# A change to a kernel

A Trainium2 kernel in raw Bass. Each change is traced through the code before it is run; then its result is given, and at the end why.

## The inputs

From the reference program:

~~~python
kernel_name = 'mk_metaformer_d2_conv_nchw128_r4_ab1854'
~~~

The reference program's inputs, by name, type and shape:

~~~text
x: float32 [2, 32, 64, 64]
L0_conv_e0b0c1: float32 [32, 32, 3, 3]
L0_conv_e0b0c2: float32 [32, 32, 3, 3]
L0_conv_e0b1c1: float32 [32, 32, 3, 3]
L0_conv_e0b1c2: float32 [32, 32, 3, 3]
L0_conv_e1b0c1: float32 [32, 32, 3, 3]
L0_conv_e1b0c2: float32 [32, 32, 3, 3]
L0_conv_e1b0ds: float32 [32, 32, 1, 1]
L0_conv_e1b1c1: float32 [32, 32, 3, 3]
L0_conv_e1b1c2: float32 [32, 32, 3, 3]
L0_conv_e2b0c1: float32 [32, 32, 3, 3]
L0_conv_e2b0c2: float32 [32, 32, 3, 3]
L0_conv_e2b0ds: float32 [32, 32, 1, 1]
L0_conv_e2b1c1: float32 [32, 32, 3, 3]
L0_conv_e2b1c2: float32 [32, 32, 3, 3]
L0_conv_dec0w: float32 [32, 32, 2, 2]
L0_conv_dec1w: float32 [32, 32, 2, 2]
L0_ffn_gate_w: float32 [16, 32]
L0_ffn_gate_b: float32 [16]
L0_ffn_weight1: float32 [16, 33, 128]
L0_ffn_weight2: float32 [16, 129, 32]
L1_conv_Wv: float32 [32, 32]
L1_conv_bv: float32 [32]
L1_conv_Wom: float32 [32, 108]
L1_conv_bom: float32 [108]
L1_conv_Wo: float32 [32, 32]
L1_conv_gamma: float32 [32]
L1_conv_beta: float32 [32]
L1_conv_Wc: float32 [32, 32]
L1_ffn_gate_w: float32 [16, 32]
L1_ffn_gate_b: float32 [16]
L1_ffn_weight1: float32 [16, 33, 128]
L1_ffn_weight2: float32 [16, 129, 32]
~~~

## The kernel

This version passes the check below. Parts that the changes do not touch are left out, as marked.

~~~python
import itertools
from contextlib import ExitStack
import numpy as np
import concourse.bass as bass
from concourse import mybir
F32 = mybir.dt.float32
I32 = mybir.dt.int32
ALU = mybir.AluOpType
ACT = mybir.ActivationFunctionType
AX_X = mybir.AxisListType.X
NI, C, HW = 2, 32, 64
R = 4
NY = HW // R
COLS = NI * NY * HW
BANK = 512
# ... lines 16 to 20 left out
G, K, CG = 4, 9, 8
SHIFT0 = -65
NSHIFT = 130
SPAN = 8
# ... lines 25 to 30 stand in the diff
VROWS = HW + SPAN - 1
VN = VROWS * CG
PY = TOP_SHIFT + VROWS
PX = TOP_SHIFT + 6 + 1 + HW
# ... lines 35 to 41 stand in the diff
S1 = ["e0b0c1", "e0b0c2", "e0b1c1", "e0b1c2", "e1b0c2", "e1b1c1", "e1b1c2", "e2b0c2", "e2b1c1", "e2b1c2"]
S2 = ["e1b0c1", "e2b0c1"]
DS = ["e1b0ds", "e2b0ds"]
# ... lines 45 to 47 left out
def columns(*sizes):
    at, out = 0, {}
    for name, n in sizes:
        out[name] = (at, at + n)
        at += n
    return out, at
# ... lines 54 to 60 stand in the diff
def constants():
    t = np.zeros((128, NCONST), np.float32)
    def put(name, a):
        lo, hi = CONST[name]
        t[:a.shape[0], lo:hi] = a
# ... lines 66 to 82 left out
    put("half", np.tile(np.eye(2).reshape(1, 4), (128, 1)))
    put("eps6", np.full((128, 1), 1e-6))
    put("eps5", np.full((128, 1), 1e-5))
    put("stack", p[:, None] % 64 == np.arange(64)[None])
    put("ones", np.ones((128, 128)))
    steps = SHIFT0 + np.arange(NSTEPS)
# ... lines 89 to 112 stand in the diff
        def sb(name, shape, dt=F32):
            return ctx.enter_context(nc.sbuf_tensor(name, shape, dt))
        def sem(name):
            return ctx.enter_context(nc.semaphore(name))
        planes = nc.dram_tensor("planes", [NI * G * PLANE], F32, kind="Internal").ap()
        X = sb("X", [128, COLS])
        cst = sb("cst", [128, NCST])
        Wo_bd = sb("Wo_bd", [128, 128])
        Wc_bd = sb("Wc_bd", [128, 128])
# ... lines 122 to 136 stand in the diff
            lo, hi = CONST[name]
            return cst[0:parts, lo:hi]
        ident = const("ident")
# ... lines 140 to 180 left out
        HY = SPAN * SLOTS * HW
        hy = area(8960, 2 * HY)
        ax = area(19200, 4 * SLOTS * HW).rearrange("p (b j t) -> p b j t", b=2, j=2)
        SHT = U
# ... lines 185 to 206 stand in the diff
        psA = ctx.enter_context(nc.psum_tensor("psA", [128, COLS], F32))
        psW = ctx.enter_context(nc.psum_tensor("psW", [128, 2, BANK], F32))
        T0 = ctx.enter_context(nc.psum_tensor("T0", [128, BANK], F32))
        T1 = ctx.enter_context(nc.psum_tensor("T1", [128, BANK], F32))
        x_in, ln_cst_in, cst_in, raw_in, small_in = [sem("x_in0"), sem("x_in1")], sem("ln_cst_in"), sem("cst_in"), sem("raw_in"), sem("small_in")
        ffn_in = sem("ffn_in")
# ... lines 213 to 228 left out
        f_pt, f_pts, f_pool, f_own, f_sum, f_rep = (sem("f_pt"), sem("f_pts"), sem("f_pool"), sem("f_own"),
                                                    sem("f_sum"), sem("f_rep"))
        f_spread, f_bd, f_h, f_hb, f_ht = sem("f_spread"), sem("f_bd"), sem("f_h"), sem("f_hb"), sem("f_ht")
        f_gelu, f_o, f_ob, f_ot, f_obs, f_y = (sem("f_gelu"), sem("f_o"), sem("f_ob"), sem("f_ot"), sem("f_obs"),
                                               sem("f_y"))
        f_one = sem("f_one")
# ... lines 235 to 241 stand in the diff
        v_loaded = [sem("v_loaded0"), sem("v_loaded1")]
        p_ready, w_sum, w_zeroed, m_ready, acc_sum, pe_turn = (sem("p_ready"), sem("w_sum"), sem("w_zeroed"),
                                                               sem("m_ready"), sem("acc_sum"), sem("pe_turn"))
        act_turn, dve_turn, sp_turn = sem("act_turn"), sem("dve_turn"), sem("sp_turn")
        d_smp, d_turn, d_val, d_wo, d_st, d_agg, d_mean, d_dev, d_varm = (
            sem("d_smp"), sem("d_turn"), sem("d_val"), sem("d_wo"), sem("d_st"), sem("d_agg"), sem("d_mean"), sem("d_dev"),
# ... lines 248 to 256 left out
        def windows(t, n, y0, ny, step=1, dx=0, w=None):
# ... lines 258 to 261 left out
        CONVS = [("e0b0c1", A[0], A[1], None, None, 64), ("e0b0c2", A[1], A[2], A[0], None, 64),
# ... lines 263 to 267 left out
        CHUNKS, FIRST_CHUNK = [], []
# ... lines 269 to 274 left out
        def psum_view(j):
            i, n, y0, ny = CHUNKS[j]
# ... lines 277 to 286 left out
        block = ctx.enter_context(nc.Block())
# ... lines 288 to 294 stand in the diff
            return psA[:, 1024 * b:1024 * b + 1024].rearrange("p (n s y) -> p n s y", n=NI, s=SPAN)
        def acc_bank(g):
            return ln_bank(g)[:, 0:BANK]
        def offsets(axis, g):
            return OM[:, (axis * G + g) * K:(axis * G + g + 1) * K, :].rearrange("p k y -> p (k y)")
        def hold(eng, value, lo, hi, reg=None, at_least=None, at_most=None):
            reg = reg or eng.alloc_register(f"held{next(held)}")
            if at_most is None and at_least is None:
                eng.reg_mov(reg, value)
                return eng.snap(reg, min_val=lo, max_val=hi)
            raw_value = scratch_of(eng)
            eng.reg_mov(raw_value, value)
            if at_most is not None:
                eng.reg_alu(reg if at_least is None else raw_value, eng.snap(raw_value), at_most, op=ALU.min)
            if at_least is not None:
                eng.reg_alu(reg, eng.snap(raw_value), at_least, op=ALU.max)
            return eng.snap(reg, min_val=lo, max_val=hi)
# ... lines 312 to 317 left out
        def registers(eng, *names):
            regs = {}
            for name in names:
                regs[name] = eng.alloc_register(name)
                eng.reg_mov(regs[name], 0)
            return regs
# ... lines 324 to 330 left out
        def spans(eng, ylo, yhi):
            tall = hold(eng, yhi - ylo + SPAN, SPAN, NSHIFT + SPAN, at_least=SPAN)
            return hold(eng, tall >> 3, 1, MAX_SPANS, at_most=MAX_SPANS)
# ... lines 334 to 352 stand in the diff
                return g, own[0], hold(eng, own[1] + ic * SPAN + SPAN, 0, TOP_SHIFT, reg=regs["next_y"], at_most=TOP_SHIFT), ic + 1
            return (hold(eng, more * -1 + (g + 1), g, g + 1, reg=regs["next_g"]),
                    hold(eng, more * (own[0] - after[0]) + after[0], 0, TOP_SHIFT, reg=regs["next_x"]),
                    hold(eng, more * (own[1] + ic * SPAN + SPAN - after[1]) + after[1], 0, TOP_SHIFT, reg=regs["next_y"],
                         at_most=TOP_SHIFT), None)
# ... lines 358 to 370 left out
        def dcn_sync(sp, l, regs):
# ... lines 372 to 385 left out
            def load_rows(b, g, x, y):
                for j in range(2):
                    src = bass.AP(planes.tensor, g * PLANE + x * PROW + y * CG + j * PROW,
# ... lines 389 to 403 stand in the diff
                m, nc_ = turns(sp, xlo, xhi), spans(sp, ylo, yhi)
                with sp.Fori(0, nc_) as ic:
                    y = hold(sp, ylo + ic * SPAN, 0, TOP_SHIFT, at_most=TOP_SHIFT)
# ... lines 407 to 411 left out
                    ng, nx, ny, _ = following(sp, regs, g, ic, nc_, (xlo, ylo), after)
# ... lines 413 to 418 stand in the diff
            for n in range(NI):
                for r in range(R):
                    src = bass.AP(x.tensor, n * C * HW * HW + r * HW, [[HW * HW, C], [R * HW, NY], [1, HW]])
                    sp.dma_start(X[32 * r:32 * r + 32, n * 1024:(n + 1) * 1024].rearrange(
                        "p (y x) -> p y x", x=HW), src).then_inc(x_in[n], 16)
            sp.dma_start(cst[:, FIRST_CONST:], consts[:, FIRST_CONST:NCST]).then_inc(cst_in, 16)
            sp.wait_ge(biases_zero, 1)
            for r in range(R):
                rows = slice(32 * r, 32 * r + 32)
                sp.dma_start(Wcat[rows], wcat).then_inc(small_in, 16)
                sp.dma_start(biases[32 * r:32 * r + 2], bias_rows.rearrange("h (t j) -> h t j", t=3)).then_inc(small_in, 16)
                sp.dma_start(wraw[rows, 0, :], wo).then_inc(small_in, 16)
                sp.dma_start(wraw[rows, 1, :], wct).then_inc(small_in, 16)
            sp.dma_start(tap_lut[:, :], tap_table).then_inc(small_in, 16)
# ... lines 433 to 439 stand in the diff
            for q in range(NQ):
                sp.wait_ge(x_upd, 3 * NQ + q + 1)
                n, half = divmod(q, 2)
# ... lines 443 to 449 left out
        def _(pool):
# ... lines 451 to 472 left out
            for ro in range(2):
                rows = slice(64 * ro, 64 * ro + 32)
# ... lines 475 to 525 left out
        def ln_bank(q):
            return [psW[:, 0], psW[:, 1], T0, T1][q]
# ... lines 528 to 552 left out
        def ln_dve(dve, i, src, ready, dst, after=None):
# ... lines 554 to 637 left out
        BOTTOM = ((slice(0, 32), 0), (slice(32, 64), 1), (slice(64, 96), 1), (slice(96, 128), 1))
# ... lines 639 to 884 left out
        def om_out(i, r):
            y0, ny = OM_GROUPS[i]
            rows = slice(R * y0 + r, R * (y0 + ny - 1) + r + 1, R)
# ... lines 888 to 890 left out
        def dcn_pe(pe, l, regs):
# ... lines 892 to 894 left out
            for i, (y0, ny) in enumerate(OM_GROUPS):
# ... lines 896 to 903 left out
                for r in range(R):
                    rows = slice(32 * r, 32 * r + 32)
                    pe.matmul(om_bank(i, r)[:, 0:140 * ny], const("ones")[rows],
                              biases[rows, 0:ny, :].rearrange("p t j -> p (t j)"), start=True, stop=False,
                              skip_group_check=True, tile_position=(32 * r, 0))
                for t in range(ny):
                    for r in range(R):
                        rows = slice(32 * r, 32 * r + 32)
# ... lines 912 to 923 left out
            clear(acc_bank(3))
            pe.wait_ge(d_spread, 2 * (l + 1))
            pe.matmul(ln_bank(1)[:, 0:144], const("ones", 72), spread_in.rearrange("p h j -> p (h j)"), start=True, stop=True,
# ... lines 927 to 989 stand in the diff
                if b % 4 == 3:
                    mm.then_inc(d_turn, 1)
            pe.wait_ge(d_val, NQ * (l + 1))
            for q in range(NQ):
                pe.matmul(bank(psA, q), Wo_bd[:, :], bank(VAL, q), start=True, stop=True).then_inc(d_wo, 1)
# ... lines 995 to 1008 left out
        def dcn_act(act, l, regs):
# ... lines 1010 to 1019 left out
            def hats(dst, src, at, done):
# ... lines 1021 to 1025 left out
                if done is not ax_ready:
                    act.sem_inc(act_turn, 1)
                act.activation(dst, dst, ACT.Relu, bias=1.0, scale=-1.0).then_inc(done, 1)
            def pair_hats(b, g, x):
                hats(ax[:, b, :, 0:TAPS], planes_of[:, bass.ds(g * TAPS, TAPS)], x, ax_ready)
            def row_hats(to, g, y, s0, n, done):
# ... lines 1032 to 1039 stand in the diff
                    .then_inc(w_zeroed, 1)
            group = [group_range(act, g) for g in range(G)]
            to = hold(act, (act.snap(regs["spans"]) & 1) * HY, 0, HY)
            pair_hats(0, 0, group[0][0])
# ... lines 1044 to 1050 stand in the diff
                m, nc_ = turns(act, xlo, xhi), spans(act, ylo, yhi)
                with act.Fori(0, nc_) as ic:
# ... lines 1053 to 1066 stand in the diff
            act.wait_ge(acc_sum, act.snap(regs["steps"]) + LEAD)
# ... lines 1068 to 1073 stand in the diff
                act.activation(dst, src, ACT.Copy).then_inc(d_val, 1)
            act.wait_ge(d_varm, l + 1)
            act.wait_ge(d_dev, 3 * l + 3)
            act.activation(small[:, 11:12], T1[:, 0:1], ACT.Sqrt, bias=const("eps5")).then_inc(d_std, 1)
# ... lines 1078 to 1085 left out
        def dcn_dve(dve, l, regs):
# ... lines 1087 to 1115 left out
            def step(ins):
                ins.then_inc(d_cmp, 1)
                own[0] += 1
            def settle():
                dve.wait_ge(d_cmp, OWN_STEPS * l + own[0])
# ... lines 1121 to 1129 left out
                step(dve.tensor_scalar(step_cmp[:, h], const("steps", 72)[:, NSTEPS * h:NSTEPS * (h + 1)],
                                       extreme[0:72, h:h + 1], None, ALU.is_le))
# ... lines 1132 to 1145 left out
                ins = dve.tensor_copy(ends_of[:, h], v[0:1].rearrange("p (a g) -> p a g", a=2))
            ins.then_inc(d_rng, 1)
# ... lines 1148 to 1183 stand in the diff
                h = hy[:, bass.ds(to + k * (HY // 4), HY // 4)].rearrange("p (s t) -> p s t", s=2)[:, :, 0:TAPS]
                dve.wait_ge(first_hats, 4 * l + k + 1)
                ins = dve.tensor_tensor(h, h, masks.rearrange("p (s t) -> p s t", s=1).broadcast_to([128, 2, TAPS]), ALU.mult)
            step(ins)
            settle()
# ... lines 1189 to 1251 stand in the diff
            dve.wait_ge(acc_sum, dve.snap(regs["steps"]) + LEAD)
# ... lines 1253 to 1258 stand in the diff
                dve.tensor_copy(dst, src).then_inc(d_val, 1)
            for q in range(NQ):
                dve.wait_ge(d_wo, NQ * l + q + 1)
                dve.bn_stats(stats[:, q, :], bank(psA, q)).then_inc(d_st, 1)
# ... lines 1263 to 1279 left out
            if l == 1:
                for q in range(NQ):
                    dve.wait_ge(d_bn, NQ + q + 1)
                    dve.tensor_tensor(rows_of(Zt, q), rows_of(Zt, q), block_rows(SHT, q), ALU.add).then_inc(d_zs, 1)
                for q in range(NQ):
                    dve.wait_ge(d_wc, q + 1)
                    dve.tensor_tensor(bank(X, q), bank(X, q), bank(psA, q), ALU.add).then_inc(x_upd, 1)
        LN_FOR = [(0, x_loaded, "eps6"), (1, x_updated(0), "eps5"), (2, x_updated(1), "eps6"),
                  (3, x_updated(2), "eps5")]
# ... lines 1289 to 1295 stand in the diff
            ln_pe(pe, 1, X, x_updated(0))
# ... lines 1297 to 1301 left out
            ffn_pe(pe, 1)
# ... lines 1303 to 1309 stand in the diff
            act.wait_ge(cst_in, 16)
# ... lines 1311 to 1317 left out
        @block.vector
# ... lines 1319 to 1326 stand in the diff
                dve.memset(bot[:, :, 0:nb, 0:w:w - 1], 0.0).then_inc(borders, 1)
# ... lines 1328 to 1340 left out
def prepare(inputs):
# ... lines 1342 to 1345 left out
    ds = np.stack([a("L0_conv_" + n)[:, :, 0, 0] for n in DS]).transpose(2, 0, 1).reshape(C, 64)
# ... lines 1347 to 1349 left out
    def planes(t):
        n = t.shape[0]
        off = t[:, :, 0:18].reshape(n, G, 3, 3, 2).transpose(0, 4, 1, 3, 2)
        mask = t[:, :, 18:27].reshape(n, 1, G, 3, 3).transpose(0, 1, 2, 4, 3)
        return np.concatenate([off, mask], axis=1).reshape(n, 108)
# ... lines 1355 to 1357 left out
    arrays = {
# ... lines 1359 to 1372 left out
        "bias_rows": np.stack([np.tile(bias, 3), np.tile(tap, 3)]),
# ... lines 1374 to 1386 left out
~~~

## The check

Each version is built for the chip and then run in the instruction-level simulator with its race detector on. The run must end, and the outputs must be finite and agree with the reference within bounds. A version can fail by a data race, a semaphore race, a deadlock, NaN or inf, wrong values, a read of memory that it has not written, or a refusal by the build. The simulator fills memory that was never written with NaN and refuses most reads of bytes that still belong to an earlier tile. The race detector takes semaphore waits and drains, with what follows from them, as order. Queue order serves between TensorE's matmuls and transposes, except in the row-tile case below; on another engine it does not order a compute instruction's write after an earlier compute instruction's read, whatever the distance. It also counts as data races, when nothing orders them, two engines on one PSUM bank and 32-partition quadrant, reads included; two matmuls from different row tiles of one tiling mode into one bank and quadrant; and two Pool instructions in which different Q7 cores both read or both write the same 16 partitions, the cores being counted from each operand's start partition. A wait on an engine's compute instruction covers its earlier compute instructions. Most reads of SBUF or PSUM bytes last written under another tensor's name are refused, padding included.

## Change 1, to the kernel above

~~~diff
--- before.py
+++ after.py
@@ -25,6 +25,7 @@
 MAX_SPANS = (NSHIFT + SPAN - 1) // SPAN
 MAX_PAIRS = NSHIFT // 2 + 1
 MIN_TURNS = 2
+NWORD = MAX_PAIRS * G * MAX_SPANS
 TOP_SHIFT = NSHIFT - 1
 SLOTS = K + 1
 TAPS = K * HW
@@ -35,7 +36,7 @@
 PROW = PY * CG
 PLANE = PX * PROW
 NSTEPS = NSHIFT - 1
-LEAD = 2
+LEAD = 4
 ZERO_REPEATS = 16
 ZERO = NI * G * PLANE // (128 * ZERO_REPEATS)
 BN_S = float(1.0 / np.sqrt(1.0 + 0.001))
@@ -54,7 +55,7 @@
 CONST, NCONST = columns(
     ("ident", 128), ("chan_mean", 128), ("chan_mean4", 4), ("eps6", 1), ("eps5", 1), ("row_mean", 128), ("same_expert", 128), ("to_expert", 32),
     ("from_expert", 128), ("quarter", 4), ("parity", 2), ("rowsel", 4), ("colsel", 4), ("half", 4),
-    ("stack", 64), ("ones", 128), ("steps", 2 * NSTEPS), ("shift", NSHIFT + 14), ("unit", 4), ("bit", K),
+    ("stack", 64), ("ones", 128), ("steps", 2 * NSTEPS), ("shift", NSHIFT + 14), ("unit", 2), ("span", MAX_SPANS), ("bit", K),
     ("own_quarter", 8), ("own_expert", 64))
 NCST = CONST["own_quarter"][0]
 FIRST_CONST = CONST["row_mean"][0]
@@ -89,24 +90,23 @@
     low = np.where(steps > SHIFT0, steps, FAR)
     put("steps", np.tile(np.concatenate([low, steps]), (128, 1)))
     put("shift", np.tile(-(SHIFT0 + np.arange(NSHIFT + 14)), (128, 1)))
-    put("unit", np.stack([2 * p + 1, 2 * p, SPAN * p + SPAN - 1, SPAN * p], axis=1))
-    put("bit", np.tile(2 ** np.arange(K), (128, 1)))
+    put("unit", np.stack([2 * p + 1, 2 * p], axis=1))
+    put("span", np.tile(SPAN * np.arange(MAX_SPANS), (128, 1)))
+    put("bit", np.tile(2 ** np.arange(K) + 2048, (128, 1)))
     return t
 def tap_lists():
-    t = np.zeros((1 << K, 2), np.int32)
+    t = np.zeros(1 << K, np.int64)
     for mask in range(1 << K):
         taps = [k for k in range(K) if mask >> k & 1]
         if len(taps) == K:
             taps = taps[1:]
-        word = 0
         for i in range(0, len(taps), 2):
             a, b = taps[i], taps[i + 1] if i + 1 < len(taps) else K
-            word |= (a | (K - b) << 4) << 4 * i
-        t[mask] = word, max((bin(mask).count("1") + 1) // 2, 1)
+            t[mask] |= (a | (K - b) << 4) << 4 * i
         if not taps:
-            t[mask, 0] = K
-    assert t.min() >= 0
-    return t.reshape(1, 2 << K)
+            t[mask] = K
+    assert 0 <= t.min() and t.max() < 1 << 31
+    return t.astype(np.int32).reshape(1, 1 << K)
 def metaformer_kernel(nc, x, convw, gate_w, gate_b, w1, w2, w2b, wcat, wo, gamma, beta,
                       wct, consts, tap_table, bias_rows, out):
     with ExitStack() as ctx:
@@ -122,15 +122,12 @@
         Wcat = sb("Wcat", [128, 140])
         biases = sb("biases", [128, 3, 140])
         wraw = sb("wraw", [128, 2, C])
-        tap_lut = sb("tap_lut", [1, 2 << K], I32)
+        tap_lut = sb("tap_lut", [1, 1 << K], I32)
         vecs = sb("vecs", [128, 2])
         stats = sb("stats", [128, 4, 6])
         small = sb("small", [128, 16])
         ranges = sb("ranges", [1, 4 * G], I32)
-        taps_x = sb("taps_x", [1, G, MAX_PAIRS], I32)
-        taps_y = sb("taps_y", [1, G, MAX_SPANS], I32)
-        rows_y = sb("rows_y", [1, G, MAX_PAIRS], I32)
-        arena = sb("arena", [128, 47240])
+        arena = sb("arena", [128, 47300])
         def area(at, n):
             return arena[:, at:at + n]
         def const(name, parts=128):
@@ -185,22 +182,27 @@
         T2 = area(25344, COLS)
         VAL = area(27392, COLS)
         Zt = area(29440, COLS)
-        Pt = area(34680, 4096).rearrange("p (b i t) -> p b i t", b=2, i=2)
-        Mt = area(38776, 2048).rearrange("p (i t) -> p i t", i=2)
+        Pt = area(34680, 2048).rearrange("p (i h t) -> p i h t", i=2, h=2)
+        Mt = area(36728, 2048).rearrange("p (i h t) -> p i h t", i=2, h=2)
         Vt = area(40824, 2 * NI * VN).rearrange("p (b n t) -> p b n t", b=2, n=NI)
         seen = area(43100, 144)
         tally = area(43244, 2)
+        words = area(26800, NWORD)[0:1, :].bitcast(I32)
+        unit_words = area(45000, G * MAX_SPANS).bitcast(I32)
+        reach = area(45068, 2 * G * MAX_SPANS * K).rearrange("p (h g i k) -> p h g i k", h=2, g=G, k=K)
+        unit_taps = area(46292, G * MAX_SPANS)
+        unit_rows = area(46360, 4 * G * MAX_SPANS).rearrange("p (h t) -> p h t", h=4)
         spread_in = area(43246, 144)[0:72, :].rearrange("p (h j) -> p h j", h=2)
         step_cmp = area(43390, 2 * NSTEPS)[0:72, :].rearrange("p (h s) -> p h s", h=2)
         extreme = area(43650, 2)
         box = area(43652, 144).rearrange("p (h a k) -> p h a k", h=2, k=K)
         base, top = area(43796, 8), area(43804, 8)
         rel = area(43812, 144).rearrange("p (h a k) -> p h a k", h=2, k=K)
-        in_reach = area(43956, 72).rearrange("p (a k) -> p a k", k=K)
-        tap_bits = area(44028, 72).rearrange("p (a k) -> p a k", k=K)
+        in_reach = area(43956, 36).rearrange("p (a k) -> p a k", k=K)
+        low_end = area(44064, 36).rearrange("p (a k) -> p a k", k=K)
+        tap_bits = area(44028, 36).rearrange("p (a k) -> p a k", k=K)
         row_ends = area(44100, 72).rearrange("p (h a k) -> p h a k", h=2, k=K)
         ends = area(44172, 8).rearrange("p (h g) -> p h g", h=2)
-        columns_of = area(44180, 12)
         first_mark = area(44193, 1)[0:1, :]
         zero_bank = area(44200, BANK)
         zeros = area(28112, ZERO)
@@ -235,7 +237,7 @@
         d_om, d_act, d_dve, d_vst = sem("d_om"), sem("d_om_act"), sem("d_om_dve"), sem("d_vst")
         d_seen, d_tr, d_spread, d_bc, d_rng, d_cmp = (sem("d_seen"), sem("d_tr"), sem("d_spread"), sem("d_bc"),
                                                       sem("d_rng"), sem("d_cmp"))
-        d_cols, d_flat, d_words = sem("d_cols"), sem("d_flat"), sem("d_words")
+        d_cols, d_words, words_read = sem("d_cols"), sem("d_words"), sem("words_read")
         pads_zero, z_bank = sem("pads_zero"), sem("z_bank")
         hat_abs, hat_y, hy_ready, ax_ready, first_hats, first_used = (
             sem("hat_abs"), sem("hat_y"), sem("hy_ready"), sem("ax_ready"), sem("first_hats"), sem("first_used"))
@@ -288,7 +290,7 @@
         OM_GROUPS = [(0, 3), (3, 3), (6, 3), (9, 3), (12, 3), (15, 1)]
         NOM = len(OM_GROUPS)
         OM_ACT = OM_DVE = 4 * NOM
-        OWN_STEPS = 20
+        OWN_STEPS = 36
         def om_bank(i, r):
             return ln_bank(r) if i % 2 == 0 else bank(psA, r)
         def w_bank(b):
@@ -334,19 +336,20 @@
         def load(eng, reg, table, at):
             eng.reg_load(reg, table[0:1, bass.ds(at, 1)])
             return eng.snap(reg, min_val=0, max_val=(1 << 31) - 1)
-        def tap_mask(eng, regs, g, ip, ic):
-            x = load(eng, regs["word_a"], taps_x[:, g, :], ip)
-            y = load(eng, regs["word_b"], taps_y[:, g, :], ic)
-            eng.reg_alu(regs["mask"], x, y, op=ALU.bitwise_and)
-            return eng.snap(regs["mask"], min_val=0, max_val=(1 << K) - 1)
-        def row_steps(eng, regs, g, ip, ic):
-            w = load(eng, regs["word_a"], rows_y[:, g, :], ip)
-            first = hold(eng, (w & 255) - ic * SPAN, 0, SPAN - 1, reg=regs["row"], at_least=0, at_most=SPAN - 1)
-            last = hold(eng, (w >> 8) - ic * SPAN, 1, SPAN, reg=regs["last"], at_most=SPAN, at_least=first + 1)
-            twice = hold(eng, last - first + 1, 2, SPAN + 1, reg=regs["last"], at_least=2)
-            count = hold(eng, twice >> 1, 1, SPAN // 2, reg=regs["rows"], at_least=1)
-            first = hold(eng, first, 0, SPAN - 2, reg=regs["row"], at_most=SPAN - count * 2, at_least=0)
-            return first, count
+        def unit_word(eng, regs, at, name="word"):
+            return load(eng, regs[name], words, at)
+        def row_pairs(eng, word, reg):
+            return hold(eng, word >> 16 & 15, 1, SPAN // 2, reg=reg, at_least=1, at_most=SPAN // 2)
+        def tap_pairs(eng, word, reg):
+            return hold(eng, word >> 12 & 15, 1, 5, reg=reg, at_least=1, at_most=5)
+        def next_spans(eng, regs, g, ic, nc):
+            here = ic + g * MAX_SPANS
+            if g == G - 1:
+                return hold(eng, here + 1, 0, G * MAX_SPANS - 1, reg=regs["after"], at_most=G * MAX_SPANS - 1)
+            more = hold(eng, ic + 1 < nc, 0, 1, reg=regs["more"])
+            return hold(eng, more * (here + 1 - (g + 1) * MAX_SPANS) + (g + 1) * MAX_SPANS, 0, G * MAX_SPANS - 1,
+                        reg=regs["after"], at_least=0, at_most=G * MAX_SPANS - 1)
+        UNIT = G * MAX_SPANS
         def following(eng, regs, g, ic, nc, own, after):
             more = hold(eng, ic + 1 < nc, 0, 1, reg=regs["more"]) if g < G - 1 else None
             if g == G - 1:
@@ -389,15 +392,17 @@
                                   [[PROW, HW], [G * PLANE, NI], [1, VN]])
                     sp.dma_start(Vt[64 * j:64 * j + 64, b], src).then_inc(v_loaded[b], 16)
             def weighed(g, ip, ic):
-                _, count = row_steps(sp, regs, g, ip, ic)
-                sp.reg_add(regs["steps"], regs["steps"], count * 2)
+                count = row_pairs(sp, unit_word(sp, regs, ip * UNIT + (ic + g * MAX_SPANS)), regs["rows"])
+                sp.reg_add(regs["steps"], regs["steps"], count * 4)
                 sp.reg_add(regs["units"], regs["units"], 1)
                 sp.wait_ge(m_ready, sp.snap(regs["steps"]))
             group = [group_range(sp, g) for g in range(G)]
             for b in range(2):
                 load_rows(b, 0, group[0][0] + 2 * b, group[0][2])
             sp.reg_add(regs["units"], regs["units"], 2)
-            sp.wait_ge(d_words, l + 1)
+            sp.wait_ge(d_cols, l + 1)
+            sp.dma_start(words.rearrange("p (i w) -> p i w", w=UNIT), unit_words[0:MAX_PAIRS, :]).then_inc(d_words, 16)
+            sp.wait_ge(d_words, 16 * (l + 1))
             for g in range(G):
                 xlo, xhi, ylo, yhi = group[g]
                 after = (group[g + 1][0], group[g + 1][2]) if g < G - 1 else None
@@ -413,6 +418,7 @@
                     for b in range(2):
                         weighed(g, m * 2 + (b - 2), ic)
                         load_rows(b, ng, nx + 2 * b, ny)
+            sp.sem_inc(words_read, 1)
         @block.sync
         def _(sp):
             sp.dma_start(cst[:, 0:FIRST_CONST], consts[:, 0:FIRST_CONST]).then_inc(ln_cst_in, 16)
@@ -433,7 +439,7 @@
             sp.dma_start(vecs[:, 0:1], bass.AP(gamma.tensor, 0, [[0, R], [1, C], [1, 1]])).then_inc(small_in, 16)
             sp.dma_start(vecs[:, 1:2], bass.AP(beta.tensor, 0, [[0, R], [1, C], [1, 1]])).then_inc(small_in, 16)
             load_ffn(sp, 0)
-            regs = registers(sp, "steps", "units", "word_a", "row", "last", "rows", "more", "next_g", "next_x", "next_y", "x")
+            regs = registers(sp, "steps", "units", "word", "rows", "more", "next_g", "next_x", "next_y", "x")
             for l in range(2):
                 dcn_sync(sp, l, regs)
             load_ffn(sp, 1)
@@ -927,63 +933,57 @@
                       skip_group_check=True).then_inc(d_bc, 1)
             clear(acc_bank(0))
             pe.wait_ge(d_cols, l + 1)
-            for g in range(G):
-                for at, col, w in ((ln_bank(2)[0:1, MAX_PAIRS * g:MAX_PAIRS * (g + 1)], g, MAX_PAIRS),
-                                   (ln_bank(2)[0:1, 300 + MAX_SPANS * g:300 + MAX_SPANS * (g + 1)], 4 + g, MAX_SPANS),
-                                   (ln_bank(1)[0:1, 144 + MAX_PAIRS * g:144 + MAX_PAIRS * (g + 1)], 8 + g, MAX_PAIRS)):
-                    mm = pe.matmul(at, columns_of[:, col:col + 1], ident[:, 0:w], start=True, stop=True,
-                                   skip_group_check=True)
-            mm.then_inc(d_flat, 1)
-            pe.wait_ge(d_words, l + 1)
             clear(acc_bank(1))
             clear(acc_bank(2))
             if l == 0:
                 pe.sem_inc(w_sum, LEAD)
                 pe.sem_inc(acc_sum, LEAD)
                 pe.sem_inc(w_zeroed, 2)
-            def sums(g, ip, ic, b):
-                mask = tap_mask(pe, regs, g, ip, ic)
-                load(pe, regs["pairs"], tap_lut, mask * 2 + 1)
+            pe.wait_ge(d_words, 16 * (l + 1))
+            def sums(at, b):
+                word = unit_word(pe, regs, at)
+                row_pairs(pe, word, regs[f"rows{b}"])
+                pairs = tap_pairs(pe, word, regs["pairs"])
                 pe.wait_ge(w_zeroed, pe.snap(regs["units"]) + 1)
                 pe.sem_inc(pe_turn, 1)
                 pe.reg_add(regs["units"], regs["units"], 1)
-                with pe.Fori(0, pe.snap(regs["pairs"], min_val=1, max_val=5)):
-                    for i in range(2):
-                        pe.wait_ge(p_ready, pe.snap(regs["taps"]) + (i + 1))
+                with pe.Fori(0, pairs):
+                    for i, h in itertools.product(range(2), range(2)):
+                        pe.wait_ge(p_ready, pe.snap(regs["taps"]) + (2 * i + h + 1))
                         pe.sem_inc(pe_turn, 1)
                         for n in range(NI):
                             rows = slice(64 * n, 64 * n + 64)
                             for j in range(2):
-                                at = 1024 * b + BANK * n
-                                mm = pe.matmul(psA[64 * j:64 * j + 64, at:at + BANK], ident[rows, rows],
-                                               Pt[rows, b, i, BANK * j:BANK * (j + 1)], start=False, stop=True,
+                                at = 1024 * b + BANK * n + BANK // 2 * h
+                                mm = pe.matmul(psA[64 * j:64 * j + 64, at:at + BANK // 2], ident[rows, rows],
+                                               Pt[rows, i, h, BANK // 2 * j:BANK // 2 * (j + 1)], start=False, stop=True,
                                                skip_group_check=True, tile_position=(64 * n, 64 * j))
                         mm.then_inc(w_sum, 1)
-                    pe.reg_add(regs["taps"], regs["taps"], 2)
-            def accumulate(g, ip, ic):
-                _, count = row_steps(pe, regs, g, ip, ic)
-                with pe.Fori(0, count):
-                    for i in range(2):
-                        pe.wait_ge(m_ready, pe.snap(regs["steps"]) + (i + 1))
+                    pe.reg_add(regs["taps"], regs["taps"], 4)
+            def accumulate(g, b):
+                with pe.Fori(0, pe.snap(regs[f"rows{b}"], min_val=1, max_val=SPAN // 2)):
+                    for i, h in itertools.product(range(2), range(2)):
+                        pe.wait_ge(m_ready, pe.snap(regs["steps"]) + (2 * i + h + 1))
                         for n in range(NI):
-                            mm = pe.matmul(acc_bank(g)[64 * n:64 * n + 64], const("stack"),
-                                           Mt[:, i, BANK * n:BANK * (n + 1)], start=False, stop=True,
+                            mm = pe.matmul(acc_bank(g)[64 * n:64 * n + 64, BANK // 2 * h:BANK // 2 * (h + 1)], const("stack"),
+                                           Mt[:, i, h, BANK // 2 * n:BANK // 2 * (n + 1)], start=False, stop=True,
                                            skip_group_check=True, tile_position=(0, 64 * n))
                         mm.then_inc(acc_sum, 1)
-                    pe.reg_add(regs["steps"], regs["steps"], 2)
+                    pe.reg_add(regs["steps"], regs["steps"], 4)
             for g in range(G):
                 xlo, xhi, ylo, yhi = group_range(pe, g)
                 m, nc_ = turns(pe, xlo, xhi), spans(pe, ylo, yhi)
                 with pe.Fori(0, nc_) as ic:
-                    sums(g, 0, ic, 0)
+                    here = ic + g * MAX_SPANS
+                    sums(here, 0)
                     with pe.Fori(1, m) as i:
-                        sums(g, i * 2 - 1, ic, 1)
-                        accumulate(g, i * 2 - 2, ic)
-                        sums(g, i * 2, ic, 0)
-                        accumulate(g, i * 2 - 1, ic)
-                    sums(g, m * 2 - 1, ic, 1)
-                    accumulate(g, m * 2 - 2, ic)
-                    accumulate(g, m * 2 - 1, ic)
+                        sums((i * 2 - 1) * UNIT + here, 1)
+                        accumulate(g, 0)
+                        sums(i * 2 * UNIT + here, 0)
+                        accumulate(g, 1)
+                    sums((m * 2 - 1) * UNIT + here, 1)
+                    accumulate(g, 0)
+                    accumulate(g, 1)
             pe.wait_ge(d_smp, NQ * (l + 1))
             for b in range(NY):
                 mm = pe.transpose(psA[:, 128 * b:128 * b + 128], SMP[:, 128 * b:128 * b + 128], ident)
@@ -1032,8 +1032,8 @@
                 dst = hy[:, bass.ds(to + s0 * (SLOTS * HW), n * SLOTS * HW)].rearrange("p (s t) -> p s t", s=n)
                 hats(dst[:, :, 0:TAPS], planes_of[:, bass.ds(g * TAPS + G * TAPS, TAPS)], y + s0, done)
             def clear_weights(b, g, ip, ic):
-                _, count = row_steps(act, regs, g, ip, ic)
-                act.reg_add(regs["steps"], regs["steps"], count * 2)
+                count = row_pairs(act, unit_word(act, regs, ip * UNIT + (ic + g * MAX_SPANS)), regs["rows"])
+                act.reg_add(regs["steps"], regs["steps"], count * 4)
                 act.wait_ge(m_ready, act.snap(regs["steps"]))
                 act.activation(psA[:, 1024 * b:1024 * b + 1024].rearrange("p (n t) -> p n t", n=NI),
                                zero_bank.rearrange("p (n t) -> p n t", n=1).broadcast_to([128, NI, BANK]), ACT.Copy)\
@@ -1044,7 +1044,7 @@
             for k in range(4):
                 row_hats(to, 0, group[0][2], 2 * k, 2, first_hats)
             pair_hats(1, 0, group[0][0] + 2)
-            act.wait_ge(d_words, l + 1)
+            act.wait_ge(d_words, 16 * (l + 1))
             for g in range(G):
                 xlo, xhi, ylo, yhi = group[g]
                 after = (group[g + 1][0], group[g + 1][2]) if g < G - 1 else None
@@ -1053,14 +1053,14 @@
                     act.reg_add(regs["spans"], regs["spans"], 1)
                     to = hold(act, (act.snap(regs["spans"]) & 1) * HY, 0, HY)
                     ng, nx, ny, _ = following(act, regs, g, ic, nc_, (xlo, ylo), after)
-                    row_hats(to, ng, ny, 0, SPAN // 2, hat_y)
+                    for half in range(2):
+                        row_hats(to, ng, ny, SPAN // 2 * half, SPAN // 2, hat_y)
                     act.wait_ge(first_used, act.snap(regs["spans"]))
                     with act.Fori(1, m) as i:
                         for b in range(2):
                             x = hold(act, xlo + i * 4 + 2 * b, 0, TOP_SHIFT + 6, reg=regs["x"], at_most=TOP_SHIFT + 6)
                             pair_hats(b, g, x)
                             clear_weights(b, g, i * 2 + (b - 2), ic)
-                    row_hats(to, ng, ny, SPAN // 2, SPAN // 2, hat_y)
                     for b in range(2):
                         pair_hats(b, ng, nx + 2 * b)
                         clear_weights(b, g, m * 2 + (b - 2), ic)
@@ -1068,6 +1068,7 @@
             for g in range(1, G, 2):
                 dst, src = smp_out(g)
                 act.activation(dst, src, ACT.Copy).then_inc(d_smp, 1)
+            act.wait_ge(words_read, l + 1)
             for k in range(1, NQ, 2):
                 act.wait_ge(d_turn, NQ * l + k + 1)
                 dst, src = val_out(k)
@@ -1148,36 +1149,57 @@
             step(dve.tensor_tensor(rel, box, base.rearrange("p (h a k) -> p h a k", h=1, k=1).broadcast_to([128, 2, 8, K]),
                                    ALU.subtract))
             settle()
-            unit = const("unit")
-            for a in range(2):
-                step(dve.tensor_scalar(tap_bits[:, 4 * a:4 * a + 4], rel[:, 0, 4 * a:4 * a + 4], unit[:, 2 * a:2 * a + 1], None,
-                                       ALU.is_le))
-            settle()
-            for a in range(2):
-                step(dve.scalar_tensor_tensor(out=in_reach[:, 4 * a:4 * a + 4], in0=rel[:, 1, 4 * a:4 * a + 4],
-                                              scalar=unit[:, 2 * a + 1:2 * a + 2], in1=tap_bits[:, 4 * a:4 * a + 4],
-                                              op0=ALU.is_ge, op1=ALU.mult))
-            settle()
+            unit, span = const("unit"), const("span").rearrange("p (g i k) -> p g i k", g=1, k=1).broadcast_to(
+                [128, G, MAX_SPANS, K])
+            def along(t, *at):
+                return t[(slice(None),) + at].rearrange("p (g i) k -> p g i k", i=1).broadcast_to([128, G, MAX_SPANS, K])
+            step(dve.tensor_scalar(tap_bits, rel[:, 0, 0:G], unit[:, 0:1], None, ALU.is_le))
+            step(dve.tensor_scalar(low_end, rel[:, 0, G:2 * G], 1.0 - SPAN, None, ALU.add))
+            step(dve.tensor_tensor(reach[:, 1], along(rel, 1, slice(G, 2 * G)), span, ALU.is_ge))
+            settle()
+            step(dve.tensor_tensor(reach[:, 0], along(low_end), span, ALU.is_le))
+            step(dve.scalar_tensor_tensor(out=in_reach, in0=rel[:, 1, 0:G], scalar=unit[:, 1:2], in1=tap_bits,
+                                          op0=ALU.is_ge, op1=ALU.mult))
+            settle()
+            step(dve.tensor_tensor(reach[:, 0], reach[:, 0], reach[:, 1], ALU.mult))
             step(dve.tensor_tensor(tap_bits, in_reach, const("bit").rearrange("p (a k) -> p a k", a=1).broadcast_to(
-                [128, 8, K]), ALU.mult))
+                [128, G, K]), ALU.mult))
             for h, v in enumerate((-200.0, 1.0)):
-                step(dve.scalar_tensor_tensor(out=row_ends[:, h], in0=rel[:, h, 4:8], scalar=v, in1=in_reach[:, 0:4],
+                step(dve.scalar_tensor_tensor(out=row_ends[:, h], in0=rel[:, h, G:2 * G], scalar=v, in1=in_reach,
                                               op0=ALU.add, op1=ALU.mult))
             settle()
+            step(dve.tensor_tensor(reach[:, 1], reach[:, 0], along(tap_bits), ALU.mult))
             step(dve.tensor_reduce(ends[:, 0], row_ends[:, 0], AX_X, ALU.min))
             step(dve.tensor_reduce(ends[:, 1], row_ends[:, 1], AX_X, ALU.max))
-            dve.tensor_reduce(columns_of[:, 0:8], tap_bits, AX_X, ALU.add)
-            settle()
-            step(dve.tensor_scalar(ends[:, 0], ends[:, 0], 200.0, None, ALU.add))
-            settle()
-            dve.scalar_tensor_tensor(out=columns_of[:, 8:12], in0=ends[:, 1], scalar=256.0, in1=ends[:, 0], op0=ALU.mult,
+            settle()
+            step(dve.tensor_reduce(unit_taps, reach[:, 1], AX_X, ALU.add))
+            starts = const("span").rearrange("p (g i) -> p g i", g=1).broadcast_to([128, G, MAX_SPANS])
+            for h in range(2):
+                step(dve.tensor_tensor(unit_rows[:, h].rearrange("p (g i) -> p g i", g=G),
+                                       ends[:, h].rearrange("p (g i) -> p g i", i=1).broadcast_to([128, G, MAX_SPANS]),
+                                       starts, ALU.subtract))
+            settle()
+            first, last, height, count = [unit_rows[:, h] for h in range(4)]
+            step(dve.tensor_scalar(first, first, 200.0, 0.0, ALU.add, ALU.max))
+            step(dve.tensor_scalar(last, last, float(SPAN), 0.0, ALU.min, ALU.max))
+            step(dve.tensor_scalar(unit_taps, unit_taps, 2048.0, 4096.0, ALU.add, ALU.max))
+            settle()
+            step(dve.tensor_scalar(first, first, float(SPAN - 1), None, ALU.min))
+            settle()
+            step(dve.tensor_tensor(height, last, first, ALU.subtract))
+            settle()
+            step(dve.tensor_scalar(count, height, 3.0, 1.0, ALU.is_ge, ALU.add))
+            settle()
+            for v in (5.0, 7.0):
+                step(dve.scalar_tensor_tensor(out=count, in0=height, scalar=v, in1=count, op0=ALU.is_ge, op1=ALU.add))
+                settle()
+            step(dve.tensor_scalar(last, count, -2.0, float(SPAN), ALU.mult, ALU.add))
+            step(dve.scalar_tensor_tensor(out=unit_taps, in0=count, scalar=65536.0, in1=unit_taps, op0=ALU.mult, op1=ALU.add))
+            settle()
+            step(dve.tensor_tensor(first, first, last, ALU.min))
+            settle()
+            dve.scalar_tensor_tensor(out=unit_words, in0=first, scalar=1048576.0, in1=unit_taps, op0=ALU.mult,
                                      op1=ALU.add).then_inc(d_cols, 1)
-            dve.wait_ge(d_flat, l + 1)
-            dve.tensor_copy(taps_x[:, :, :], ln_bank(2)[0:1, 0:G * MAX_PAIRS].rearrange("p (g i) -> p g i", g=G))
-            dve.tensor_copy(taps_y[:, :, :], ln_bank(2)[0:1, 300:300 + G * MAX_SPANS].rearrange("p (g i) -> p g i", g=G))
-            dve.tensor_copy(rows_y[:, :, :], ln_bank(1)[0:1, 144:144 + G * MAX_PAIRS].rearrange("p (g i) -> p g i", g=G))\
-                .then_inc(d_words, 1)
-            dve.wait_ge(d_words, l + 1)
             masks = OM.rearrange("p j y -> p (j y)")[:, 2 * G * TAPS:2 * G * TAPS + TAPS]
             to = hold(dve, (dve.snap(regs["spans"]) & 1) * HY, 0, HY)
             for k in range(4):
@@ -1189,63 +1211,83 @@
             assert own[0] == OWN_STEPS, own[0]
             if l == 0:
                 dve.wait_ge(pads_zero, 2)
-            def weights(g, ip, ic, b, rows_at):
-                mask = tap_mask(dve, regs, g, ip, ic)
-                load(dve, regs["list"], tap_lut, mask * 2)
-                load(dve, regs["pairs"], tap_lut, mask * 2 + 1)
-                dve.reg_mov(regs["gate"], dve.snap(regs["ended"]) + LEAD)
+            def fetch(b, at):
+                word = unit_word(dve, regs, at, f"word{b}")
+                dve.reg_load(regs[f"list{b}"], tap_lut[0:1, bass.ds(word & 511, 1)])
+            def word_held(b):
+                return dve.snap(regs[f"word{b}"], min_val=0, max_val=(1 << 23) - 1)
+            def plan_rows(b):
+                row_pairs(dve, word_held(b), regs["rows"])
+                hold(dve, word_held(b) >> 20 & 7, 0, SPAN - 2, reg=regs["first"])
+            def weights(b, rows_at, next_at):
                 dve.reg_mov(regs["ended"], dve.snap(regs["taps"]))
                 dve.reg_add(regs["hats"], regs["hats"], 1)
                 dve.wait_ge(ax_ready, dve.snap(regs["hats"]))
                 dve.sem_inc(dve_turn, 1)
-                with dve.Fori(0, dve.snap(regs["pairs"], min_val=1, max_val=5)):
-                    w = dve.snap(regs["list"])
+                with dve.Fori(0, dve.snap(regs[f"pairs{b}"], min_val=1, max_val=5)):
+                    w = dve.snap(regs[f"list{b}"], min_val=0, max_val=(1 << 31) - 1)
                     slots = (hold(dve, (w & 15) * HW, 0, K * HW, reg=regs["slot0"]),
                              hold(dve, (w >> 4 & 15) * -HW + K * HW, 0, K * HW, reg=regs["slot1"]))
-                    for i in range(2):
-                        along_y = hy[:, bass.ds(rows_at, HY)].rearrange("p (j s t) -> p j s t", j=1, s=SPAN)[
-                            :, :, :, bass.ds(slots[i], HW)]
+                    for i, h in itertools.product(range(2), range(2)):
+                        along_y = hy[:, bass.ds(rows_at + h * (HY // 2), HY // 2)].rearrange(
+                            "p (j s t) -> p j s t", j=1, s=SPAN // 2)[:, :, :, bass.ds(slots[i], HW)]
                         along_x = ax[:, b].rearrange("p j (s t) -> p j s t", s=1)[:, :, :, bass.ds(slots[i], HW)]
-                        dve.wait_ge(w_sum, dve.snap(regs["gate"]) + i)
-                        dve.tensor_tensor(Pt[:, b, i].rearrange("p (j s y) -> p j s y", j=2, s=SPAN),
-                                          along_y.broadcast_to([128, 2, SPAN, HW]), along_x.broadcast_to([128, 2, SPAN, HW]),
-                                          ALU.mult).then_inc(p_ready, 1)
-                    dve.reg_mov(regs["list"], w >> 8)
-                    dve.reg_add(regs["taps"], regs["taps"], 2)
-                    dve.reg_mov(regs["gate"], dve.snap(regs["taps"]) + (LEAD - 1))
-            def weigh(g, ip, ic, b, summed):
-                first, count = row_steps(dve, regs, g, ip, ic)
+                        dve.wait_ge(w_sum, dve.snap(regs["taps"]) + (2 * i + h + 1))
+                        dve.tensor_tensor(Pt[:, i, h].rearrange("p (j s y) -> p j s y", j=2, s=SPAN // 2),
+                                          along_y.broadcast_to([128, 2, SPAN // 2, HW]),
+                                          along_x.broadcast_to([128, 2, SPAN // 2, HW]), ALU.mult).then_inc(p_ready, 1)
+                        if (i, h) == (0, 0):
+                            fetch(1 - b, next_at)
+                    dve.reg_mov(regs[f"list{b}"], w >> 8)
+                    dve.reg_add(regs["taps"], regs["taps"], 4)
+            def weigh(b, summed):
+                dve.reg_mov(regs["step"], dve.snap(regs["first"]))
+                dve.reg_mov(regs["bound"], dve.snap(regs["rows"]))
                 dve.wait_ge(w_sum, dve.snap(summed) + LEAD)
                 dve.wait_ge(v_loaded[b], dve.snap(regs["loads"]) * 16 + (32 - 16 * b))
                 dve.reg_add(regs["loads"], regs["loads"], 1)
-                with dve.Fori(0, count) as t:
-                    for i in range(2):
-                        s = hold(dve, first + t * 2 + i, 0, SPAN - 1, reg=regs["step"])
-                        w = psA[:, 1024 * b:1024 * b + 1024].rearrange("p (n t) -> p n t", n=NI)[:, :, bass.ds(s * HW, HW)]
-                        dve.wait_ge(acc_sum, dve.snap(regs["steps"]) + (LEAD - 1 + i))
-                        dve.tensor_tensor(Mt[:, i].rearrange("p (n y c) -> p n y c", n=NI, c=CG),
-                                          Vt[:, b, :, bass.ds(s * CG, HW * CG)].rearrange("p n (y c) -> p n y c", c=CG),
-                                          w.rearrange("p n (y c) -> p n y c", c=1).broadcast_to([128, NI, HW, CG]),
+                with dve.Fori(0, dve.snap(regs["bound"], min_val=1, max_val=SPAN // 2)):
+                    s = dve.snap(regs["step"], min_val=0, max_val=SPAN - 2)
+                    for i, h in itertools.product(range(2), range(2)):
+                        w = psA[:, 1024 * b:1024 * b + 1024].rearrange("p (n t) -> p n t", n=NI)[
+                            :, :, bass.ds((s + i) * HW + HW // 2 * h, HW // 2)]
+                        v = Vt[:, b, :, bass.ds((s + i) * CG + HW // 2 * CG * h, HW // 2 * CG)]
+                        dve.wait_ge(acc_sum, dve.snap(regs["steps"]) + (2 * i + h + 1))
+                        dve.tensor_tensor(Mt[:, i, h].rearrange("p (n y c) -> p n y c", n=NI, c=CG),
+                                          v.rearrange("p n (y c) -> p n y c", c=CG),
+                                          w.rearrange("p n (y c) -> p n y c", c=1).broadcast_to([128, NI, HW // 2, CG]),
                                           ALU.mult).then_inc(m_ready, 1)
-                    dve.reg_add(regs["steps"], regs["steps"], 2)
+                        if (i, h) == (0, 0):
+                            tap_pairs(dve, word_held(b), regs[f"pairs{b}"])
+                        if (i, h) == (0, 1):
+                            plan_rows(1 - b)
+                    dve.reg_add(regs["steps"], regs["steps"], 4)
+                    dve.reg_add(regs["step"], regs["step"], 2)
+            dve.wait_ge(d_words, 16 * (l + 1))
+            fetch(0, 0)
+            tap_pairs(dve, word_held(0), regs["pairs0"])
+            plan_rows(0)
             for g in range(G):
                 xlo, xhi, ylo, yhi = group_range(dve, g)
                 m, nc_ = turns(dve, xlo, xhi), spans(dve, ylo, yhi)
                 with dve.Fori(0, nc_) as ic:
+                    here = ic + g * MAX_SPANS
                     done = dve.snap(regs["spans"])
                     rows_at = hold(dve, (done & 1) * HY, 0, HY)
                     dve.wait_ge(hy_ready, done * 2 + 1)
                     dve.sem_inc(dve_turn, 1)
-                    weights(g, 0, ic, 0, rows_at)
+                    weights(0, rows_at, here + UNIT)
                     dve.memset(first_mark, 0.0).then_inc(first_used, 1)
+                    tap_pairs(dve, word_held(1), regs["pairs1"])
+                    after = next_spans(dve, regs, g, ic, nc_)
                     with dve.Fori(1, m) as i:
-                        weights(g, i * 2 - 1, ic, 1, rows_at)
-                        weigh(g, i * 2 - 2, ic, 0, regs["ended"])
-                        weights(g, i * 2, ic, 0, rows_at)
-                        weigh(g, i * 2 - 1, ic, 1, regs["ended"])
-                    weights(g, m * 2 - 1, ic, 1, rows_at)
-                    weigh(g, m * 2 - 2, ic, 0, regs["ended"])
-                    weigh(g, m * 2 - 1, ic, 1, regs["taps"])
+                        weights(1, rows_at, i * 2 * UNIT + here)
+                        weigh(0, regs["ended"])
+                        weights(0, rows_at, i * 2 * UNIT + UNIT + here)
+                        weigh(1, regs["ended"])
+                    weights(1, rows_at, after)
+                    weigh(0, regs["ended"])
+                    weigh(1, regs["taps"])
                     dve.reg_add(regs["spans"], regs["spans"], 1)
             dve.reg_add(regs["hats"], regs["hats"], 2)
             dve.reg_add(regs["loads"], regs["loads"], 2)
@@ -1253,6 +1295,7 @@
             for g in range(0, G, 2):
                 dst, src = smp_out(g)
                 dve.tensor_copy(dst, src).then_inc(d_smp, 1)
+            dve.wait_ge(words_read, l + 1)
             for k in range(0, NQ, 2):
                 dve.wait_ge(d_turn, NQ * l + k + 1)
                 dst, src = val_out(k)
@@ -1289,7 +1332,7 @@
         @block.tensor
         def _(pe):
             pe.wait_ge(ln_cst_in, 16)
-            regs = registers(pe, "taps", "steps", "units", "word_a", "word_b", "mask", "pairs", "row", "last", "rows")
+            regs = registers(pe, "taps", "steps", "units", "word", "pairs", "rows0", "rows1")
             ln_pe(pe, 0, X, x_loaded)
             unet_pe(pe)
             pe.wait_ge(cst_in, 16)
@@ -1303,7 +1346,7 @@
         @block.scalar
         def _(act):
             act.wait_ge(ln_cst_in, 16)
-            regs = registers(act, "abses", "steps", "spans", "word_a", "row", "last", "rows", "more", "next_g", "next_x", "next_y", "x")
+            regs = registers(act, "abses", "steps", "spans", "word", "rows", "more", "next_g", "next_x", "next_y", "x")
             banded_act(act)
             ln_act(act, 0, "eps6")
             unet_act(act)
@@ -1319,8 +1362,8 @@
         def _(dve):
             dve.memset(biases[:, :, :], 0.0).then_inc(biases_zero, 1)
             dve.wait_ge(ln_cst_in, 16)
-            regs = registers(dve, "taps", "ended", "gate", "steps", "hats", "spans", "loads", "word_a", "word_b", "mask", "list",
-                             "pairs", "row", "last", "rows", "slot0", "slot1", "step")
+            regs = registers(dve, "taps", "ended", "steps", "hats", "spans", "loads", "word0", "word1", "list0", "list1", "pairs0",
+                             "pairs1", "first", "rows", "slot0", "slot1", "step", "bound", "more", "after")
             for top, bot in A + B + D:
                 nb, w = top.shape[2], top.shape[3]
                 dve.memset(top[:, :, 0:nb, 0:w:w - 1], 0.0).then_inc(borders, 1)
~~~

### Trace

1. Hunks in order.
 - Constants: `NWORD`, `LEAD` 2 to 4; `unit` shrinks, `span` is added, `bit` becomes 2^k + 2048; `tap_lut` halves.
 - SBUF: three small tables go, the arena becomes 47300. `Pt` and `Mt` are split into (i, h). New: `words`, `unit_words`, `reach`, `unit_taps`, `unit_rows`, `low_end`.
 - Semaphores: `d_flat` goes, `words_read` comes, `d_words` becomes a DMA semaphore. `OWN_STEPS` 36.
 - SP: DMA of `unit_words` to `words`. PE: quarter steps. ACT: both `row_hats` halves early. DVE: word arithmetic, prefetch, quarter steps.

2. Spaces. `MAX_PAIRS` = 66, `MAX_SPANS` = 17, so `UNIT` = 68 and `NWORD` = 4488; `words` spans 26800 to 31288. `unit_words` ends at 45068, `reach` (1224) at 46292, `unit_taps` at 46360, `unit_rows` (272) at 46632, under 47300. `Pt` 34680 to 36728 and `Mt` to 38776 do not meet `Vt` at 40824. `in_reach` ends at 43992, `tap_bits` at 44064, `low_end` at 44100. The arena grows 240 bytes and the constants 60; the removed tables free more. Left-out areas above 44712 cannot be checked.

3. Does the step count hold? Gone: two `tap_bits`, two `in_reach`, one `ends` add, 5. Added: 3 (is_le, low_end, reach 1), 2, 1 (reach product), 1 (reach times bits), 1 (reduce), 2 (`unit_rows`), 3 clamps, 1 min, 1 height, 1 count, 2 in the loop, 2 (`last`, `unit_taps`), 1 min, total 21. 20 - 5 + 21 = 36, matching the assert.

4. Are the DVE writes and reads separated? The Trainium skill's VectorE page says the DRAIN does not make same-engine read-after-write safe. `reach[:, 0]` is written, settled, multiplied in place, settled, then read into `reach[:, 1]`, whose earlier read is also settled. `tap_bits` is rewritten only after `in_reach` read it and a settle. `height` is settled before `count`; each loop trip settles; `last` is overwritten after that. The unsettled `unit_words` write touches nothing that DVE writes before `dve.wait_ge(d_words, 16 * (l + 1))`. Closed.

5. Word value. With n taps the sum is mask + 2048n; adding 2048 and max 4096 gives bits 12 up equal to (n+1)//2: n = 0 gives 1, n = 1 gives 1, n = 9 gives 5. The mask keeps bits 0 to 8. Height 1 or 2 gives count 1, 3 gives 2, 5 gives 3, 7 gives 4. `first` is at most 8 - 2*count, so at most 6. The word stays under 7*2^20 < 2^24, exact in fp32 and written as int32. An empty unit whose pair has no tap in reach gives first 7, last 0, count 1, first 6, and list K, both zero slots. The nine-tap list holds eight taps; the fifth trip sees 0, tap 0 and slot K. `reach` tests low - 7 <= 8i and high >= 8i, the old bounds.

6. Operands. `along` gives [128, 4, 17, 9], partition plus three free dims, as the sampling products use. `tensor_reduce` writes [128, 68] from a [4, 17] grid: same element count and order. Whether the builder wants equal rank is not shown. The DMA pairs [1, 66, 68] with [66, 68]; the `vecs` loads likewise give a flat destination a source of more dims.

7. `words` delivery. SP waits `d_cols`, DMAs, and SP, PE, ACT and DVE each wait 16*(l+1) before `reg_load`; one DMA per layer feeds it, so 16 and 32 are unambiguous. Row ip, column g*17+ic lands at ip*68 + g*17 + ic. The last index is 65*68 + 67 = 4487, inside 4488.

8. Is the overlap with `VAL`, `Zt`, `T2`, `zeros` ordered? After sampling, `VAL` is written behind `words_read` (SP done) and `d_turn`. `d_turn` follows PE's own loads and its wait on `d_smp`, which both ACT and DVE increment after their loads. So all four readers precede the `VAL` writes. Before the DMA, `d_cols` follows `d_bc` and PE's earlier work. The wait for the `zeros` reads lies in left-out lines; SP already reads the zero-padded `planes` in `load_rows` ahead of the DMA. `SMP`'s place is left out.

9. Ring of four. `Pt[i, h]` waits `w_sum >= taps + 2i + h + 1`. First trip, taps = 0: 1 to 4 against the seed 4. Second, taps = 4: slot 0 needs 5, the seed plus the first matmul group that read slot 0. A last trip at taps = 4k needs 4k+1 to 4k+4, with the same meaning. PE waits `p_ready` taps+1 to taps+4 and adds 4. `Mt` and `acc_sum` behave alike; ACT and SP add count*4, matching four `m_ready` per row pair. `weigh` waits ended + 4, or taps + 4 in a span's last call, all of that unit's groups.

10. Geometry. PE writes columns 256h to 256h+255 of bank n, rows 4h to 4h+3 of the span; `Pt` holds j*256 in that order. `weigh` reads (s+i)*64 + 32h, at most 7*64+64 = 512; `Vt` reaches 56+512 = 568 = `VN`. Row tiles n write different banks. ACT's clear and DVE's reads keep their b separation.

11. Prefetch. Start: word0 = u0, pairs0, rows and first of u0. weights(0) fetches u1; pairs1 follows. weights(1) fetches u2 into word0; weigh(0) copied u0's first and rows, then computes pairs0 from u2 and plans u1. weights(0) fetches u3; weigh(1) uses u1, takes pairs1 from u3 and plans u2. At the span's end word0 is the unit at `after`; weigh(0) plans the last unit, and weigh(1) plans the next span's u0. The stale pairs1 is replaced after the next weights(0). `bound` is a copy, so `plan_rows` cannot change a running loop. PE keeps rows0 and rows1 across sums in the same pattern.

12. Could the earlier second `row_hats` overwrite live rows? The target is the other `hy` buffer, last read in the previous span; ACT's last `clear_weights` there waited for `m_ready` of the last unit, after all its `weights`. The first half relied on that same wait. DVE's `hy_ready` wait is met no later.

13. Deadlock? weights(1) needs PE on u1, whose zeroing needs only earlier weighing. weigh(0) needs accumulate(0), which PE reaches after sums(1). The hats and masks precede the `d_words` waits. No cycle.

14. Dropped waits. `clear(acc_bank(1))` and `clear(acc_bank(2))` now follow only `d_cols`; the flatten copies that read those banks are gone, and DVE's `box` read precedes `d_cols`.

15. Forecast: no printed line yields a fault. The riskiest access is `words` laid over `VAL`, closed by `dve.wait_ge(words_read, l + 1)` with the `d_smp` to `d_turn` chain. What remains is unseen arena neighbours, register pressure and the reduce's output rank.

Verdict before the run: it passes the check (chance of passing: 77 in 100).

### Result

The version passed the check.

## Why change 1 passed

A near version failed with a data race:

~~~text
PsumBankConflict: PSUM bank conflict (core 0): DVE READ(psW) and the earlier PE WRITE(psW) both use PSUM bank 5, partitions 0-31, and nothing orders them: the earlier instruction is PE instruction #600 and engine DVE is only synchronized with PE instructions through #598.
Prior Instruction I-4979 :  PE Matmult out=[dt.float32@psW_set+512:[[1024, 128], [1, 512]]] in=[dt.float32@arena_set+44200:[[47300, 128], [1, 512]], dt.float32@cst_set:[[1318, 128], [1, 128]]] start_tensor_calc=True stop_tensor_calc=True tile_size=(128, 128) tile_position=(0, 0) 
[cut]
~~~

From that version to this one:

~~~diff
--- before.py
+++ after.py
@@ -933,4 +933,5 @@
                       skip_group_check=True).then_inc(d_bc, 1)
             clear(acc_bank(0))
+            pe.wait_ge(d_cols, l + 1)
             clear(acc_bank(1))
             clear(acc_bank(2))
~~~

The weakest place is the pair of clears in `dcn_pe`. `acc_bank(1)` is `ln_bank(1)[:, 0:BANK]`, the bank into which the `spread_in` matmul has just put the offset extremes that DVE reads. Formerly `clear(acc_bank(1))` stood behind the flatten matmuls and `pe.wait_ge(d_words, l + 1)`. The change deletes both, so `pe.wait_ge(d_cols, l + 1)` alone holds the clear back.

That wait is enough. `d_cols` is raised by the last DVE operation, which writes `unit_words`, after the reads of that bank and several `settle()` calls. The check counts a wait on an engine's compute instruction as covering its earlier compute instructions.

The near version lacks exactly this line. Its message names PE WRITE(psW) at offset 512, with `arena` 44200 (`zero_bank`) as an operand, in bank 5: the clear of `acc_bank(1)`. DVE was ordered with PE through #598 and the clear is #600, which fits `d_bc` on the spread matmul with `clear(acc_bank(0))` between. The DVE read is likely the one that fetches the spread values; the message gives no id for it.

The deciding rule comes from the check's text and the message: two engines on one bank and quadrant need an order, reads included. The Trainium skill's PSUM page agrees, and says the hardware does not arbitrate.

The trace in hindsight. The forecast was right. Step 14 decided it: it saw that the clears "now follow only `d_cols`" and that the `box` read precedes `d_cols`, which is the order whose loss the near version shows. Step 15 ranked `words` over `VAL` as the riskiest access, while the demonstrated break lies in step 14. The pass settles for the build and simulator the doubts about the reduce's output rank, register pressure, and the arena neighbours above 44712. Steps 2 and 8 rested partly on left-out lines, for those neighbours, the reads of `zeros` and the place of `SMP`.

To carry over. When a change deletes a PE block together with the waits inside it, check that the next PE write into each PSUM bank still waits for the other engine's last read of that bank.
